# A change to a kernel

A Trainium2 kernel in raw Bass. Each change is traced through the code before it is run; then its result is given, and at the end why.

## The inputs

From the reference program:

~~~python
kernel_name = 'mk_adaln_ffn_d1_seqx_r2_9ae607'
~~~

The reference program's inputs, by name, type and shape:

~~~text
x: float32 [64, 128, 512]
itok_B_0_2: int32 [64]
L0_cond_W1: float32 [512, 128]
L0_cond_b1: float32 [128]
L0_cond_v: float32 [128]
L0_ffn_sim_matrix: float32 [512, 8]
L0_ffn_gates: float32 [8]
L0_ffn_q_proj: float32 [8, 512, 128]
L0_ffn_k_proj: float32 [8, 512, 128]
L0_ffn_v_proj: float32 [8, 512, 128]
L0_ffn_o_proj: float32 [8, 128, 512]
~~~

## The kernel

This version passes the check below. Parts that the changes do not touch are left out, as marked.

~~~python
import concourse.bass as bass
from concourse import mybir
from contextlib import ExitStack
class Tile:
    RING = 6
    def __init__(self, lap, c):
        self.lap, self.c = lap, c
    def back(self, d):
        return Tile(self.lap, self.c - d)
    @property
    def n(self):
        return self.lap * self.RING + self.c
    def slot(self, ring):
        return self.c % ring
    def turn(self, ring):
        return self.lap * (self.RING // ring) + self.c // ring
def routed_ffn_kernel(nc: bass.Bass, x, itok, W1, b1, v, sim, gates, wq, wk, wv, wo, out):
    fp32, fp16, i32 = mybir.dt.float32, mybir.dt.float16, mybir.dt.int32
    bf16 = mybir.dt.bfloat16
    ALU = mybir.AluOpType
    ACT = mybir.ActivationFunctionType
    AX = mybir.AxisListType
    B, S, C = x.shape
    P = 128
    A = W1.shape[1]
    E = sim.shape[1]
    D = wq.shape[2]
    NC = C // P
    D3 = 3 * D
    assert S == P and A == P and D == P
    EPS = 1e-12
    NEG = -1e30
    OFF = 1e9
    SX = 16.0
    SW = 64.0
    SA = 64.0
    ISQ = float(D) ** -0.5
    LAGS = (0, 1, 1, 2, 3, 4)
    LAG_M, LAG_A, LAG_O = LAGS[2], LAGS[4], LAGS[5]
    LOOP_FROM = Tile.RING + LAG_O + (B - LAG_O) % Tile.RING
    LAPS = (B - LOOP_FROM) // Tile.RING
    XR = Tile.RING
    assert XR == LAG_O + 2
    ctx = ExitStack()
    with ctx:
        def sb(name, shape, dt=fp32):
            return ctx.enter_context(nc.sbuf_tensor(name, shape, dt))
        def pb(name, shape, dt=fp32):
            return ctx.enter_context(nc.psum_tensor(name, shape, dt))
        def sem(name):
            return ctx.enter_context(nc.semaphore(name))
        ident = sb("ident", [P, P])
        ident16 = sb("ident16", [P, P], fp16)
        ones = sb("ones", [P, P])
        after_j = sb("after_j", [P, S])
        before_j = sb("before_j", [P, S])
# ... lines 57 to 62 left out
        NT = 5
# ... lines 64 to 70 left out
        v_wide = sb("v_wide", [P, P])
        sim_sb = sb("sim_sb", [P, NC, E])
        sim_sq = sb("sim_sq", [P, NC, E])
        sim_norm = sb("sim_norm", [P, E])
        sim_hl = sb("sim_hl", [P, NC, 2, E], fp16)
        halves = sb("halves", [P, E])
        bit_e = sb("bit_e", [P, E])
        ones16 = sb("ones16", [P, P], fp16)
        ones_bf = sb("ones_bf", [P, 1], bf16)
        zeros16 = sb("zeros16", [P, C], fp16)
        sig = sb("sig", [P, E])
        WR = 3
        w_raw = sb("w_raw", [P, WR, NC * D3])
        wo_raw = sb("wo_raw", [P, WR, C])
        w_hi = sb("w_hi", [P, E, NC, D3], fp16)
# ... lines 86 to 97 left out
        p1 = sb("p1", [P, S])
        sum1 = sb("sum1", [P, 2])
        p1T = sb("p1T", [P, S])
        PR = 3
        pool_hl = sb("pool_hl", [P, PR, 2, NC * S], fp16)
        pool_sq = sb("pool_sq", [P, NC, S])
        sq_hi = sb("sq_hi", [P, NC, S], bf16)
        sq_lo = sb("sq_lo", [P, NC, S], bf16)
        lg = sb("lg", [P, 2 * E + 1])
        lg_sum = sb("lg_sum", [P, E])
        norm = sb("norm", [P, 4])
        logit = sb("logit", [P, E])
        diff = sb("diff", [P, E, E])
        beats = sb("beats", [P, E, E])
# ... lines 112 to 138 left out
        ps_front = pb("ps_front", [P, 512])
# ... lines 140 to 150 left out
        sim_ss_copied = sem("sim_ss_copied")
        sim_norm_ready = sem("sim_norm_ready")
        gate_exp_ready = sem("gate_exp_ready")
        kinds_ready = sem("kinds_ready")
        W1_hi_ready = sem("W1_hi_ready")
        setup_done = sem("setup_done")
        w_hi_ready = sem("w_hi_ready")
        w_split = sem("w_split")
# ... lines 159 to 172 left out
        p1_ready = sem("p1_ready")
        p1T_ready = sem("p1T_ready")
        p1T_copied = sem("p1T_copied")
        pool_ready = sem("pool_ready")
        pool_hi_ready = sem("pool_hi_ready")
        pool_sq_ready = sem("pool_sq_ready")
        sq_hi_ready = sem("sq_hi_ready")
        sq_split = sem("sq_split")
        pool_split = sem("pool_split")
        lg_ready = sem("lg_ready")
        lg_copied = sem("lg_copied")
        route_steps = sem("route_steps")
        bit_steps = sem("bit_steps")
        chosen_ready = sem("chosen_ready")
# ... lines 187 to 209 left out
        ao_e_ready = sem("ao_e_ready")
        ao_hi_ready = sem("ao_hi_ready")
        ao_split = sem("ao_split")
        out_ready = sem("out_ready")
        y_ready = sem("y_ready")
        SMALL_DMAS = 6
        WEIGHT_PARTS = E // LAGS[3]
        def after(eng, semaphore, value):
            if not isinstance(value, int) or value > 0:
                eng.wait_ge(semaphore, value)
        def stages(lap, c, peeled):
            tiles = [Tile(lap, c - lag) for lag in LAGS]
            return [None if peeled and not 0 <= t.n < B else t for t in tiles]
        def slots(eng, one_slot, laps=LAPS):
            for c in range(LOOP_FROM):
                one_slot(*stages(0, c, True))
            with eng.Fori(0, laps) as lap:
                for u in range(Tile.RING):
                    one_slot(*stages(lap, LOOP_FROM + u, False))
            for c in range(LOOP_FROM, B + LAG_O - laps * Tile.RING):
                one_slot(*stages(laps, c, True))
        block = ctx.enter_context(nc.Block())
        @block.sync
        def _(sp):
            sp.dma_start(W1_raw[:], W1.rearrange("(c p) a -> p c a", p=P)).then_inc(small_in, 16)
            sp.dma_start(x_sb[:, 0, :], x[0, :, :]).then_inc(x_in[0], 16)
            sp.dma_start(sim_sb[:], sim.rearrange("(c p) e -> p c e", p=P)).then_inc(small_in, 16)
            sp.dma_start(b1_sb[:], b1.rearrange("(a o) -> a o", o=1)).then_inc(small_in, 16)
            sp.dma_start(v_sb[:], v.rearrange("(a o) -> a o", o=1)).then_inc(small_in, 16)
            sp.dma_start(itok_sb[:], itok.rearrange("(o b) -> o b", o=1).broadcast_to([P, B])).then_inc(small_in, 16)
            sp.dma_start(sig[:], gates.rearrange("(o e) -> o e", o=1).broadcast_to([P, E])).then_inc(small_in, 16)
            sp.dma_start(x_sb[:, 1, :], x[1, :, :]).then_inc(x_in[1], 16)
            for e in range(E):
                after(sp, w_split, e - WR + 1)
                raw = w_raw[:, e % WR, :].rearrange("p (c t d) -> p c t d", c=NC, t=3)
                for t, w in enumerate((wq, wk, wv)):
                    sp.dma_start(raw[:, :, t, :], w[e, :, :].rearrange("(c p) d -> p c d", p=P))\
                      .then_inc(w_in[e % WR], 16)
                sp.dma_start(wo_raw[:, e % WR, :], wo[e, :, :]).then_inc(w_in[e % WR], 16)
                if 2 <= e < XR:
                    sp.dma_start(x_sb[:, e, :], x[e, :, :]).then_inc(x_in[e], 16)
            def slot(F, R, M, Q, A_, O):
                ahead = F.back(-1) if F is not None else None
                if ahead is not None and not (isinstance(ahead.n, int) and (ahead.n < XR or ahead.n >= B)):
                    sp.dma_start(x_sb[:, ahead.slot(XR), :],
                                 x[bass.ds(ahead.n, 1), :, :].rearrange("o s c -> (o s) c"))\
                      .then_inc(x_in[ahead.slot(XR)], 16)
                if O is not None:
                    sp.wait_ge(y_ready, O.n + 1)
                    sp.dma_start(out[bass.ds(O.n, 1), :, :].rearrange("o s c -> (o s) c"),
                                 y_sb[:, O.slot(2), :]).then_inc(y_stored[O.slot(2)], 16)
            slots(sp, slot, LAPS - 1)
            for par in range(2):
                sp.wait_ge(y_stored[par], 16 * (B // 2))
        @block.gpsimd
        def _(pool):
            steps = [0]
            def link(ins):
                steps[0] += 1
                ins.then_inc(pool_setup, 1)
                pool.wait_ge(pool_setup, steps[0])
# ... lines 271 to 273 left out
            link(pool.tensor_copy(ident16[:], ident[:]))
            link(pool.memset(ones[:], 1.0))
            link(pool.memset(after_j[:], 0.0))
            link(pool.memset(before_j[:], 0.0))
# ... lines 278 to 288 left out
            link(pool.memset(halves[:], 0.5))
            for e in range(E):
                last = pool.memset(bit_e[:, e:e + 1], float(2 ** e))
            link(last)
            link(pool.memset(ones16[:], 1.0))
            link(pool.memset(zeros16[:], 0.0))
            link(pool.memset(ones_bf[:], 1.0))
            pool.iota(j_int[:], pattern=[[0, 1]], base=0, channel_multiplier=1).then_inc(consts_ready, 1)
            pool.wait_ge(sim_ss_copied, 1)
            pool.tensor_tensor(out=sim_norm[:], in0=sim_norm[:], in1=halves[:], op=ALU.pow).then_inc(sim_norm_ready, 1)
            pool.wait_ge(kinds_ready, 1)
            BIAS_STEPS = 5
            def slot(F, R, M, Q, A_, O):
                if R is not None:
                    pool.wait_ge(lg_copied, R.n + 1)
                    pool.tensor_tensor(out=norm[:, 0:1], in0=lg[:, 2 * E:2 * E + 1], in1=half[:], op=ALU.pow)\
                        .then_inc(norm_ready, 1)
                if F is None:
                    return
                kcol = kind[:, F.slot(XR), :]
                count = [0]
                def link(ins):
                    count[0] += 1
                    ins.then_inc(pool_steps, 1)
                    pool.wait_ge(pool_steps, F.n * BIAS_STEPS + count[0])
                after(pool, qkv_copied, F.n + 1 - XR)
                link(pool.tensor_copy(kcol, kinds[:, bass.ds(F.n, 1), :].rearrange("p o t -> p (o t)")))
                after(pool, max1_ready, F.n - 1)
                b = bias[:, F.slot(2), :]
                link(pool.tensor_tensor(out=b, in0=after_j[:], in1=kcol[:, 0:1].broadcast_to([P, S]), op=ALU.mult))
                link(pool.tensor_tensor(out=bias_tmp[:], in0=before_j[:], in1=kcol[:, 1:2].broadcast_to([P, S]), op=ALU.mult))
                link(pool.tensor_tensor(out=b, in0=b, in1=bias_tmp[:], op=ALU.add))
                link(pool.tensor_tensor(out=bias_tmp[:], in0=at_j[:], in1=kcol[:, 2:3].broadcast_to([P, S]), op=ALU.mult))
                pool.tensor_tensor(out=b, in0=b, in1=bias_tmp[:], op=ALU.add).then_inc(bias_ready, 1)
                assert count[0] == BIAS_STEPS
                pool.wait_ge(sq_hi_ready, F.n + 1)
                pool.tensor_tensor(out=sq_lo[:], in0=pool_sq[:], in1=sq_hi[:], op=ALU.subtract).then_inc(sq_split, 1)
            slots(pool, slot)
        @block.scalar
        def _(act):
            act.wait_ge(small_in, 16 * SMALL_DMAS)
            act.activation(W1_hi[:], W1_raw[:], ACT.Copy, scale=SW).then_inc(W1_hi_ready, 1)
            act.activation(sig[:], sig[:], ACT.Exp, scale=-1.0).then_inc(gate_exp_ready, 1)
            def weight_high(e):
                act.wait_ge(w_in[e % WR], 64 * (e // WR + 1))
                act.activation(w_hi[:, e, :, :].rearrange("p c n -> p (c n)"), w_raw[:, e % WR, :], ACT.Copy,
                               scale=SW)
                act.activation(wo_hi[:, e, :], wo_raw[:, e % WR, :], ACT.Copy, scale=SW).then_inc(w_hi_ready, 1)
            act.wait_ge(setup_done, 1)
            def weight_part(Q, F, part):
                if Q is None and F is not None:
                    weight_high(F.n * WEIGHT_PARTS + part)
            def slot(F, R, M, Q, A_, O):
                if F is not None:
                    act.wait_ge(xT_ready, F.n + 1)
                    act.activation(xT_hi[:], ps_tall[:], ACT.Copy, scale=SX).then_inc(xT_hi_ready, 1)
                weight_part(Q, F, 0)
                if F is not None:
                    act.wait_ge(h_ready, F.n + 1)
                    act.activation(h_sb[:], ps_front[:, 0:S], ACT.Tanh, bias=b1_sb[:], scale=1.0 / (SX * SW))\
                        .then_inc(tanh_done, 1)
                if A_ is not None:
                    act.wait_ge(qkT_ready, A_.n + 1)
                    act.activation(qkT[:].rearrange("p t s -> p (t s)"), ps_attn[:, 0:2 * S], ACT.Copy)\
                        .then_inc(qkT_copied, 1)
                if R is not None:
                    act.wait_ge(masked_ready, R.n + 1)
                    act.activation(rexp[:], masked[:], ACT.Exp, bias=best[:, 2:3], accum_out=rsum[:, 0:1])\
                        .then_inc(rexp_done, 1)
                if F is not None:
                    act.wait_ge(max1_ready, F.n + 1)
                    act.activation(p1[:], s1[:], ACT.Exp, bias=m1[:], accum_out=sum1[:, 0:1])\
                        .then_inc(exp1_done, 1)
                if A_ is not None:
                    act.wait_ge(max2_ready, A_.n + 1)
                    act.activation(p2[:], s2[:], ACT.Exp, bias=m2[:], accum_out=sum2[:, 0:1])\
                        .then_inc(exp2_done, 1)
                if M is not None:
                    act.wait_ge(mask_ready, M.n + 1)
                    after(act, pooled_e_ready, M.n * E)
                    act.activation(mask_wide[:].rearrange("p e s -> p (e s)"),
                                   ps_wide[:].rearrange("p h n -> p (h n)"), ACT.Copy).then_inc(mask_copied, 1)
                weight_part(Q, F, 1)
                weight_part(Q, F, 2)
                if F is not None:
                    act.wait_ge(p1T_ready, F.n + 1)
                    act.activation(p1T[:], ps_front[:, 0:S], ACT.Copy).then_inc(p1T_copied, 1)
                if A_ is not None:
                    act.wait_ge(p2T_ready, A_.n + 1)
                    act.activation(p2T[:], ps_attn[:, 0:S], ACT.Copy).then_inc(p2T_copied, 1)
                weight_part(Q, F, 3)
                if F is not None:
                    act.wait_ge(pool_ready, F.n + 1)
                    after(act, pooled_e_ready, (F.n + 1 - PR) * E)
                    act.activation(pool_hl[:, F.slot(PR), 0, :], ps_tall[:].rearrange("p c s -> p (c s)"), ACT.Copy,
                                   scale=SX).then_inc(pool_hi_ready, 1)
                    after(act, sq_split, F.n)
                    act.activation(pool_sq[:], ps_tall[:], ACT.Square).then_inc(pool_sq_ready, 1)
                    after(act, lg_ready, F.n)
                    act.wait_ge(pool_sq_ready, F.n + 1)
                    act.activation(sq_hi[:], pool_sq[:], ACT.Copy).then_inc(sq_hi_ready, 1)
                if A_ is not None:
                    act.wait_ge(ao_ready, A_.n + 1)
                    act.activation(aoT[:], ps_attn[:, 0:S], ACT.Copy).then_inc(ao_copied, 1)
                    act.wait_ge(ao_e_ready, A_.n + 1)
                    act.activation(ao_hi[:, A_.slot(2), :, :], ao_e[:], ACT.Copy).then_inc(ao_hi_ready, 1)
                if Q is not None:
                    act.wait_ge(qkv_ready, Q.n + 1)
                    act.activation(qkv[:], ps_qkv[Q.slot(2)][:, 0:D3], ACT.Identity, scale=kind[:, Q.slot(XR), 4:5])\
                        .then_inc(qkv_copied, 1)
            slots(act, slot)
        @block.vector
        def _(dve):
            steps = [0]
            def link(ins):
                steps[0] += 1
                ins.then_inc(dve_setup, 1)
                dve.wait_ge(dve_setup, steps[0])
            dve.wait_ge(small_in, 16 * SMALL_DMAS)
            dve.tensor_tensor(out=sim_sq[:], in0=sim_sb[:], in1=sim_sb[:], op=ALU.mult).then_inc(sim_sq_ready, 1)
            dve.wait_ge(W1_hi_ready, 1)
            dve.scalar_tensor_tensor(out=W1_lo[:], in0=W1_raw[:], scalar=SW, in1=W1_hi[:], op0=ALU.mult,
                                     op1=ALU.subtract)
            dve.wait_ge(consts_ready, 1)
            dve.tensor_scalar(v_wide[:], ones[:], v_sb[:], None, ALU.mult)
            link(dve.tensor_copy(counts[:, 0:1], j_int[:]))
            link(dve.tensor_scalar(counts[:, 1:2], counts[:, 0:1], -1.0, float(S), ALU.mult, ALU.add))
            link(dve.tensor_scalar(counts[:, 0:1], counts[:, 0:1], 1.0, None, ALU.add))
            link(dve.memset(counts[:, 2:3], float(S - 1)))
            link(dve.reciprocal(counts[:], counts[:]))
            link(dve.tensor_copy(kinds_tmp[:], itok_sb[:]))
            link(dve.tensor_scalar(kinds[:, :, 0], kinds_tmp[:], 0.0, None, ALU.is_equal))
            link(dve.tensor_scalar(kinds[:, :, 1], kinds_tmp[:], 1.0, None, ALU.is_equal))
            link(dve.tensor_tensor(out=kinds[:, :, 2], in0=kinds[:, :, 0], in1=kinds[:, :, 1], op=ALU.add))
            link(dve.tensor_scalar(kinds[:, :, 2], kinds[:, :, 2], -1.0, 1.0, ALU.mult, ALU.add))
            link(dve.tensor_scalar(kinds[:, :, 3], kinds[:, :, 0], counts[:, 0:1], None, ALU.mult))
            link(dve.scalar_tensor_tensor(out=kinds_tmp[:], in0=kinds[:, :, 1], scalar=counts[:, 1:2],
                                          in1=kinds[:, :, 3], op0=ALU.mult, op1=ALU.add))
            link(dve.scalar_tensor_tensor(out=kinds[:, :, 3], in0=kinds[:, :, 2], scalar=counts[:, 2:3],
                                          in1=kinds_tmp[:], op0=ALU.mult, op1=ALU.add))
            dve.tensor_scalar(kinds[:, :, 4], kinds[:, :, 3], 1.0 / (SX * SW), None, ALU.mult)\
               .then_inc(kinds_ready, 1)
            dve.wait_ge(sim_ss_ready, 1)
            dve.tensor_copy(sim_norm[:], ps_front[:, 0:E]).then_inc(sim_ss_copied, 1)
            dve.wait_ge(sim_norm_ready, 1)
            link(dve.tensor_scalar(sim_norm[:], sim_norm[:], EPS, None, ALU.max))
            link(dve.reciprocal(sim_norm[:], sim_norm[:]))
            for c in range(NC):
                last = dve.tensor_tensor(out=sim_sb[:, c, :], in0=sim_sb[:, c, :], in1=sim_norm[:], op=ALU.mult)
            link(last)
            link(dve.tensor_scalar(sim_sb[:], sim_sb[:], SW, None, ALU.mult))
            link(dve.tensor_copy(sim_hl[:, :, 0, :], sim_sb[:]))
            link(dve.tensor_tensor(out=sim_hl[:, :, 1, :], in0=sim_sb[:], in1=sim_hl[:, :, 0, :], op=ALU.subtract))
            dve.wait_ge(gate_exp_ready, 1)
            link(dve.tensor_scalar(sig[:], sig[:], 1.0, None, ALU.add))
            dve.reciprocal(sig[:], sig[:]).then_inc(setup_done, 1)
            dve.wait_ge(setup_done, 1)
            def weight_low(e):
                dve.wait_ge(w_hi_ready, e + 1)
                dve.scalar_tensor_tensor(out=w_lo[:, e, :, :].rearrange("p c n -> p (c n)"),
                                         in0=w_raw[:, e % WR, :], scalar=SW,
                                         in1=w_hi[:, e, :, :].rearrange("p c n -> p (c n)"),
                                         op0=ALU.mult, op1=ALU.subtract)
                dve.scalar_tensor_tensor(out=wo_lo[:, e, :], in0=wo_raw[:, e % WR, :], scalar=SW,
                                         in1=wo_hi[:, e, :], op0=ALU.mult, op1=ALU.subtract).then_inc(w_split, 1)
            def weight_part(Q, F, part):
                if Q is None and F is not None:
                    weight_low(F.n * WEIGHT_PARTS + part)
            FRONT_STEPS, ATTN_STEPS, BIT_STEPS, ROUTE_STEPS = 2, 2, 1, 11
            class Steps:
                def __init__(self, semaphore, tile, per_tile):
                    self.semaphore, self.tile, self.per_tile, self.count = semaphore, tile, per_tile, 0
                def mark(self, ins):
                    self.count += 1
                    assert self.count <= self.per_tile
                    ins.then_inc(self.semaphore, 1)
                def wait(self):
                    dve.wait_ge(self.semaphore, self.tile.n * self.per_tile + self.count)
            def mask_experts(M, first, end):
                if M is None:
                    return
                for e in range(first, end):
                    if e == 0:
                        dve.wait_ge(mask_copied, M.n + 1)
                        after(dve, qkv_ready, M.n - 1)
                    dve.tensor_tensor(
                        out=pooled_e[:, M.slot(2), e, :, :].rearrange("p h (c s) -> p (h c) s", s=S),
                        in0=pool_hl[:, M.slot(PR), :, :].rearrange("p h (c s) -> p (h c) s", s=S),
                        in1=mask_wide[:, e:e + 1, :].broadcast_to([P, 2 * NC, S]),
                        op=ALU.mult).then_inc(pooled_e_ready, 1)
            def expert_bits(M):
                if M is None:
                    return
                steps = Steps(bit_steps, M, BIT_STEPS)
                dve.wait_ge(counts_ready, M.n + 1)
# ... lines 484 to 486 left out
                with nc.allow_low_precision("small integers"):
                    dve.tensor_reduce(out=active_bits[:, M.slot(XR):M.slot(XR) + 1], in_=active[:], axis=AX.X,
                                      op=ALU.add).then_inc(bits_ready, 1)
            def xT_low(F):
                dve.wait_ge(xT_hi_ready, F.n + 1)
                dve.scalar_tensor_tensor(out=xT_lo[:], in0=ps_tall[:], scalar=SX, in1=xT_hi[:],
                                         op0=ALU.mult, op1=ALU.subtract).then_inc(xT_split, 1)
            def masked_scores(F, A_):
                if F is not None:
# ... lines 496 to 513 left out
            def normalise(F, A_):
                if F is not None:
                    front = Steps(front_steps, F, FRONT_STEPS)
                    front.count = 1
                    dve.wait_ge(exp1_done, F.n + 1)
                    front.mark(dve.reciprocal(sum1[:, 1:2], sum1[:, 0:1]))
                if A_ is not None:
                    attn = Steps(attn_steps, A_, ATTN_STEPS)
                    attn.count = 1
                    dve.wait_ge(exp2_done, A_.n + 1)
                    attn.mark(dve.reciprocal(sum2[:, 1:2], sum2[:, 0:1]))
                if F is not None:
                    front.wait()
                    dve.tensor_scalar(p1[:], p1[:], sum1[:, 1:2], None, ALU.mult).then_inc(p1_ready, 1)
                if A_ is not None:
                    attn.wait()
                    dve.tensor_scalar(p2[:], p2[:], sum2[:, 1:2], None, ALU.mult).then_inc(p2_ready, 1)
            def pooled_low(F):
                dve.wait_ge(pool_sq_ready, F.n + 1)
                dve.scalar_tensor_tensor(out=pool_hl[:, F.slot(PR), 1, :],
                                         in0=ps_tall[:].rearrange("p c s -> p (c s)"), scalar=SX,
                                         in1=pool_hl[:, F.slot(PR), 0, :], op0=ALU.mult, op1=ALU.subtract)\
                   .then_inc(pool_split, 1)
            def weighted_attention(A_):
                dve.wait_ge(weight_wide_ready, A_.n + 1)
                dve.wait_ge(ao_copied, A_.n + 1)
                dve.tensor_tensor(out=ao_e[:], in0=ps_wide[:].rearrange("p h (e s) -> p (h e) s", s=S),
                                  in1=aoT[:].rearrange("p (o s) -> p o s", o=1).broadcast_to([P, E, S]),
                                  op=ALU.mult).then_inc(ao_e_ready, 1)
            def weighted_low(A_):
                dve.wait_ge(ao_hi_ready, A_.n + 1)
                dve.tensor_tensor(out=ao_lo[:, A_.slot(2), :, :], in0=ao_e[:], in1=ao_hi[:, A_.slot(2), :, :],
                                  op=ALU.subtract).then_inc(ao_split, 1)
            def add_x(O):
                dve.wait_ge(out_ready, O.n + 1)
                after(dve, y_stored[O.slot(2)], 16 * O.turn(2))
                dve.scalar_tensor_tensor(out=y_sb[:, O.slot(2), :], in0=ps_out[:], scalar=1.0 / (SA * SW),
                                         in1=x_sb[:, O.slot(XR), :], op0=ALU.mult, op1=ALU.add)\
                   .then_inc(y_ready, 1)
            class Router:
                def __init__(self, R):
                    self.R = R
                    self.steps = Steps(route_steps, R, ROUTE_STEPS)
                    self.mask, self.w_hi, self.w_lo = (route[:, R.slot(XR), i, :] for i in range(3))
                def take_products(self):
                    dve.wait_ge(lg_ready, self.R.n + 1)
                    dve.tensor_copy(lg[:], ps_front[:, 0:2 * E + 1]).then_inc(lg_copied, 1)
                def guarded_norm(self):
                    dve.wait_ge(norm_ready, self.R.n + 1)
                    self.steps.mark(dve.tensor_scalar(norm[:, 1:2], norm[:, 0:1], kind[:, self.R.slot(XR), 3:4], EPS,
                                                      ALU.mult, ALU.max))
                def inverse_norm(self):
                    self.steps.wait()
                    self.steps.mark(dve.reciprocal(norm[:, 2:3], norm[:, 1:2]))
                def join_parts(self):
                    dve.tensor_tensor(out=lg_sum[:], in0=lg[:, 0:E], in1=lg[:, E:2 * E], op=ALU.add)
                def logit_scale(self):
                    self.steps.wait()
                    self.steps.mark(dve.tensor_scalar(norm[:, 3:4], norm[:, 2:3], kind[:, self.R.slot(XR), 4:5], None,
                                                      ALU.mult))
                def logits(self):
                    self.steps.wait()
                    self.steps.mark(dve.scalar_tensor_tensor(out=logit[:], in0=lg_sum[:], scalar=norm[:, 3:4],
                                                             in1=sig[:], op0=ALU.mult, op1=ALU.subtract))
# ... lines 578 to 585 left out
                def comparisons(self):
                    self.steps.wait()
                    dve.tensor_tensor(out=beats[:], in0=diff[:], in1=tie[:], op=ALU.is_gt)
                    dve.tensor_scalar(best[:, 2:3], best[:, 0:1], -1.0, 0.0, ALU.mult, ALU.min)
                    self.steps.mark(dve.tensor_scalar(best[:, 1:2], best[:, 0:1], 0.0, None, ALU.is_le))
                def ranks(self):
                    self.steps.wait()
                    self.steps.mark(dve.tensor_reduce(out=rank[:], in_=beats[:], axis=AX.X, op=ALU.add))
                def two_best(self):
                    self.steps.wait()
                    self.steps.mark(dve.tensor_scalar(top2[:], rank[:], 2.0, best[:, 1:2], ALU.is_lt, ALU.mult))
                def set_mask(self):
                    self.steps.wait()
                    dve.tensor_tensor(out=self.mask, in0=top2[:], in1=positive[:], op=ALU.max)\
                       .then_inc(chosen_ready, 1)
                def gate(self):
                    dve.wait_ge(chosen_ready, self.R.n + 1)
                    dve.scalar_tensor_tensor(out=gated[:], in0=logit[:], scalar=0.0, in1=self.mask,
                                             op0=ALU.max, op1=ALU.mult)
                    self.steps.mark(dve.tensor_scalar(masked[:], self.mask, -1.0, OFF, ALU.add, ALU.mult))
                def masked_logits(self):
                    self.steps.wait()
                    dve.tensor_tensor(out=masked[:], in0=masked[:], in1=gated[:], op=ALU.add)\
                       .then_inc(masked_ready, 1)
                def inverse_sum(self):
                    dve.wait_ge(rexp_done, self.R.n + 1)
                    self.steps.mark(dve.reciprocal(rsum[:, 1:2], rsum[:, 0:1]))
                def weights(self):
                    self.steps.wait()
                    dve.tensor_scalar(rw[:], rexp[:], rsum[:, 1:2], SA, ALU.mult, ALU.mult)
                    self.steps.mark(dve.tensor_scalar(self.w_hi, rexp[:], rsum[:, 1:2], SA, ALU.mult, ALU.mult))
                def weights_low(self):
                    self.steps.wait()
                    dve.tensor_tensor(out=self.w_lo, in0=rw[:], in1=self.w_hi, op=ALU.subtract)\
                       .then_inc(route_ready, 1)
                    assert self.steps.count == ROUTE_STEPS
            def slot(F, R, M, Q, A_, O):
                def run(step, tile):
                    if tile is not None:
                        step(tile)
                router = Router(R) if R is not None else None
                def route_step(step):
                    if router is not None:
                        step(router)
                run(xT_low, F)
                route_step(Router.take_products)
                weight_part(Q, F, 0)
                mask_experts(Q, 6, 7)
                route_step(Router.guarded_norm)
                for step in (Router.inverse_norm, Router.join_parts, Router.logit_scale, Router.logits, Router.differences,
                             Router.comparisons, Router.ranks, Router.two_best, Router.set_mask, Router.gate,
                             Router.masked_logits):
                    route_step(step)
                mask_experts(Q, 7, 8)
                masked_scores(F, A_)
                route_step(Router.inverse_sum)
                normalise(F, A_)
                route_step(Router.weights)
                weight_part(Q, F, 1)
                weight_part(Q, F, 2)
                mask_experts(M, 0, 1)
                route_step(Router.weights_low)
                mask_experts(M, 1, 6)
                weight_part(Q, F, 3)
                run(pooled_low, F)
                run(expert_bits, M)
                run(weighted_attention, A_)
                run(add_x, O)
                run(weighted_low, A_)
            slots(dve, slot)
        @block.tensor
        def _(pe):
            pe.wait_ge(consts_ready, 1)
            pe.wait_ge(sim_sq_ready, 1)
            for c in range(NC):
                last = pe.matmul(ps_front[:, 0:E], ones[:], sim_sq[:, c, :], start=(c == 0), stop=(c == NC - 1))
            last.then_inc(sim_ss_ready, 1)
            pe.wait_ge(setup_done, 1)
            def transpose_x(F):
                after(pe, pool_split, F.n)
                pe.wait_ge(x_in[F.slot(XR)], 16 * F.turn(XR) + 16)
                for c in range(NC):
                    last = pe.transpose(ps_tall[:, c, :], x_sb[:, F.slot(XR), c * P:(c + 1) * P], ident[:])
                last.then_inc(xT_ready, 1)
            def split_products(psum, pairs, semaphore):
                for i, (left, right) in enumerate(pairs):
                    last = pe.matmul(psum, left, right, start=(i == 0), stop=(i == len(pairs) - 1))
                last.then_inc(semaphore, 1)
            def hidden(F):
                after(pe, lg_copied, F.n)
                pe.wait_ge(xT_split, F.n + 1)
                split_products(ps_front[:, 0:S],
                               [(w[:, c, :], t[:, c, :]) for c in range(NC)
                                for w, t in ((W1_hi, xT_hi), (W1_hi, xT_lo), (W1_lo, xT_hi))], h_ready)
            def scores(F):
                pe.wait_ge(tanh_done, F.n + 1)
                pe.matmul(ps_front[:, 0:S], v_wide[:], h_sb[:], start=True, stop=True).then_inc(score_ready, 1)
            def transpose_p1(F):
                pe.wait_ge(p1_ready, F.n + 1)
                pe.transpose(ps_front[:, 0:S], p1[:], ident[:]).then_inc(p1T_ready, 1)
            def pooling(F):
                pe.wait_ge(p1T_copied, F.n + 1)
                for c in range(NC):
                    last = pe.matmul(ps_tall[:, c, :], x_sb[:, F.slot(XR), c * P:(c + 1) * P], p1T[:],
                                     start=True, stop=True)
                last.then_inc(pool_ready, 1)
            def router_products(R):
                pe.wait_ge(pool_split, R.n + 1)
                pe.wait_ge(sq_split, R.n + 1)
                after(pe, bits_ready, R.n)
                hi = pool_hl[:, R.slot(PR), 0, :].rearrange("p (c s) -> p c s", c=NC)
                lo = pool_hl[:, R.slot(PR), 1, :].rearrange("p (c s) -> p c s", c=NC)
                for c in range(NC):
                    pe.matmul(ps_front[:, 0:2 * E], hi[:, c, :], sim_hl[:, c, :, :].rearrange("p h e -> p (h e)"),
                              start=(c == 0), stop=False)
                    pe.matmul(ps_front[:, 0:E], lo[:, c, :], sim_hl[:, c, 0, :], start=False, stop=(c == NC - 1))
                for c in range(NC):
                    pe.matmul(ps_front[:, 2 * E:2 * E + 1], sq_hi[:, c, :], ones_bf[:], start=(c == 0), stop=False)
                    last = pe.matmul(ps_front[:, 2 * E:2 * E + 1], sq_lo[:, c, :], ones_bf[:], start=False,
                                     stop=(c == NC - 1))
                last.then_inc(lg_ready, 1)
            def widen_mask(M):
                pe.wait_ge(chosen_ready, M.n + 1)
                after(pe, ao_e_ready, M.n - (LAG_A - LAG_M))
                for e in range(E):
                    last = pe.matmul(ps_wide[:, e // 4, (e % 4) * S:(e % 4 + 1) * S],
                                     route[:, M.slot(XR), 0, e:e + 1].broadcast_to([P, P]), ident16[:],
                                     start=True, stop=True)
                last.then_inc(mask_ready, 1)
            def count_tokens(M, F):
                if F is not None:
                    pe.wait_ge(p1T_copied, F.n + 1)
                pe.matmul(ps_front[:, 0:E], ones16[:], route[:, M.slot(XR), 0, :], start=True, stop=True)\
                  .then_inc(counts_ready, 1)
            def widen_weights(A_, M):
# ... lines 721 to 723 left out
                for e in range(E):
                    for h in (1, 2):
                        last = pe.matmul(ps_wide[:, e // 4, (e % 4) * S:(e % 4 + 1) * S],
                                         route[:, A_.slot(XR), h, e:e + 1].broadcast_to([P, P]), ident16[:],
                                         start=(h == 1), stop=(h == 2))
                last.then_inc(weight_wide_ready, 1)
            def load_bits(tile):
                pe.wait_ge(bits_ready, tile.n + 1)
                pe.sem_inc(bits_seen, 1)
                return pe.value_load(active_bits[0:1, tile.slot(XR):tile.slot(XR) + 1])
            def close_bank(psum, semaphore):
                pe.matmul(psum[:, 0:2], zeros16[:, 0:P], zeros16[:, 0:2], start=False, stop=True).then_inc(semaphore, 1)
            def sum_products(psum, products, e, bits):
                if e == 0:
                    pe.matmul(psum, *products[0], start=True, stop=False)
                    products = products[1:]
                with pe.If((bits & (1 << e)) != 0):
                    for a, b in products:
                        pe.matmul(psum, a, b, start=False, stop=False)
# ... lines 743 to 752 left out
            def transpose_qk(A_):
                pe.wait_ge(qkv_copied, A_.n + 1)
                pe.transpose(ps_attn[:, 0:S], qkv[:, 0:D], ident[:])
                pe.transpose(ps_attn[:, S:2 * S], qkv[:, D:2 * D], ident[:]).then_inc(qkT_ready, 1)
            def attention_scores(A_):
                pe.wait_ge(qkT_copied, A_.n + 1)
                pe.matmul(ps_attn[:, 0:S], qkT[:, 0, :], qkT[:, 1, :], start=True, stop=True).then_inc(s2_ready, 1)
            def transpose_p2(A_):
                pe.wait_ge(p2_ready, A_.n + 1)
                pe.transpose(ps_attn[:, 0:S], p2[:], ident[:]).then_inc(p2T_ready, 1)
            def attention_output(A_):
                pe.wait_ge(p2T_copied, A_.n + 1)
                pe.matmul(ps_attn[:, 0:S], qkv[:, 2 * D:D3], p2T[:], start=True, stop=True).then_inc(ao_ready, 1)
            def out_expert(O, e, bits):
                if e == 0:
# ... lines 768 to 772 left out
            def slot(F, R, M, Q, A_, O):
                def q(*experts):
                    for e in experts if Q is not None else ():
                        qkv_expert(Q, e, q_bits)
                def o(*experts):
                    for e in experts if O is not None else ():
                        out_expert(O, e, o_bits)
                def run(step, tile, *more):
                    if tile is not None:
                        step(tile, *more)
                if O is not None:
                    o_bits = load_bits(O)
                run(transpose_x, F)
                if Q is not None:
                    q_bits = load_bits(Q)
                run(router_products, R)
                q(0, 1)
                o(0)
                run(hidden, F)
                run(transpose_qk, A_)
                o(1, 2)
                q(2)
                run(scores, F)
                run(attention_scores, A_)
                q(3)
                run(widen_mask, M)
                q(4)
                o(3, 4)
                run(transpose_p1, F)
                run(transpose_p2, A_)
                run(widen_weights, A_, M)
                o(5)
                run(pooling, F)
                run(attention_output, A_)
                run(count_tokens, M, F)
                o(6, 7)
                if O is not None:
                    close_bank(ps_out[:], out_ready)
                q(5, 6, 7)
                if Q is not None:
                    close_bank(ps_qkv[Q.slot(2)][:, 0:D3], qkv_ready)
            slots(pe, slot)
_INS = ['x', 'itok_B_0_2', 'L0_cond_W1', 'L0_cond_b1', 'L0_cond_v', 'L0_ffn_sim_matrix', 'L0_ffn_gates',
        'L0_ffn_q_proj', 'L0_ffn_k_proj', 'L0_ffn_v_proj', 'L0_ffn_o_proj']
def kernel(**inputs):
    import numpy as _np
    import concourse.bacc as _bacc
    from concourse import mybir as _mybir
    from concourse.bass_utils import run_bass_kernel_spmd as _run
    nc = _bacc.Bacc("TRN2", target_bir_lowering=False, num_devices=1)
    arrays, args = {}, []
    for name in _INS:
        a = _np.ascontiguousarray(inputs[name])
        arrays[f"in_{name}_dram"] = a
        args.append(nc.dram_tensor(f"in_{name}_dram", a.shape, _mybir.dt.from_np(a.dtype), kind="ExternalInput").ap())
    shape = inputs['x'].shape
    args.append(nc.dram_tensor("out_0_dram", shape, _mybir.dt.float32, kind="ExternalOutput").ap())
    routed_ffn_kernel(nc, *args)
    r = _run(nc, [arrays], core_ids=[0])
    return r.results[0]["out_0_dram"]
~~~

## The check

Each version is built for the chip and then run in the instruction-level simulator with its race detector on. The run must end, and the outputs must be finite and agree with the reference within bounds. A version can fail by a data race, a semaphore race, a deadlock, NaN or inf, wrong values, a read of memory that it has not written, or a refusal by the build. The simulator fills memory that was never written with NaN and refuses most reads of bytes that still belong to an earlier tile.

## Change 1, to the kernel above

~~~diff
--- before.py
+++ after.py
@@ -16,7 +16,6 @@
         return self.lap * (self.RING // ring) + self.c // ring
 def routed_ffn_kernel(nc: bass.Bass, x, itok, W1, b1, v, sim, gates, wq, wk, wv, wo, out):
     fp32, fp16, i32 = mybir.dt.float32, mybir.dt.float16, mybir.dt.int32
-    bf16 = mybir.dt.bfloat16
     ALU = mybir.AluOpType
     ACT = mybir.ActivationFunctionType
     AX = mybir.AxisListType
@@ -76,7 +75,6 @@
         halves = sb("halves", [P, E])
         bit_e = sb("bit_e", [P, E])
         ones16 = sb("ones16", [P, P], fp16)
-        ones_bf = sb("ones_bf", [P, 1], bf16)
         zeros16 = sb("zeros16", [P, C], fp16)
         sig = sb("sig", [P, E])
         WR = 3
@@ -101,8 +99,8 @@
         PR = 3
         pool_hl = sb("pool_hl", [P, PR, 2, NC * S], fp16)
         pool_sq = sb("pool_sq", [P, NC, S])
-        sq_hi = sb("sq_hi", [P, NC, S], bf16)
-        sq_lo = sb("sq_lo", [P, NC, S], bf16)
+        sq_half = sb("sq_half", [P, 2, S])
+        sq_sum = sb("sq_sum", [P, S])
         lg = sb("lg", [P, 2 * E + 1])
         lg_sum = sb("lg_sum", [P, E])
         norm = sb("norm", [P, 4])
@@ -176,8 +174,8 @@
         pool_ready = sem("pool_ready")
         pool_hi_ready = sem("pool_hi_ready")
         pool_sq_ready = sem("pool_sq_ready")
-        sq_hi_ready = sem("sq_hi_ready")
-        sq_split = sem("sq_split")
+        sq_halved = sem("sq_halved")
+        sq_summed = sem("sq_summed")
         pool_split = sem("pool_split")
         lg_ready = sem("lg_ready")
         lg_copied = sem("lg_copied")
@@ -213,10 +211,17 @@
         out_ready = sem("out_ready")
         y_ready = sem("y_ready")
         SMALL_DMAS = 6
-        WEIGHT_PARTS = E // LAGS[3]
+        HIGH_DUE = ((2, 0, 1, 1), (1, 0, 0, 1), (1, 1, 0, 0))
+        LOW_DUE = ((1, 1, 0, 1), (1, 1, 0, 0), (1, 1, 1, 0))
+        assert sum(sum(row) for row in HIGH_DUE) == sum(sum(row) for row in LOW_DUE) == E
         def after(eng, semaphore, value):
             if not isinstance(value, int) or value > 0:
                 eng.wait_ge(semaphore, value)
+        def due(table, F, part):
+            if F is None or not isinstance(F.n, int) or F.n >= len(table):
+                return range(0)
+            first = sum(sum(row) for row in table[:F.n]) + sum(table[F.n][:part])
+            return range(first, first + table[F.n][part])
         def stages(lap, c, peeled):
             tiles = [Tile(lap, c - lag) for lag in LAGS]
             return [None if peeled and not 0 <= t.n < B else t for t in tiles]
@@ -292,7 +297,6 @@
             link(last)
             link(pool.memset(ones16[:], 1.0))
             link(pool.memset(zeros16[:], 0.0))
-            link(pool.memset(ones_bf[:], 1.0))
             pool.iota(j_int[:], pattern=[[0, 1]], base=0, channel_multiplier=1).then_inc(consts_ready, 1)
             pool.wait_ge(sim_ss_copied, 1)
             pool.tensor_tensor(out=sim_norm[:], in0=sim_norm[:], in1=halves[:], op=ALU.pow).then_inc(sim_norm_ready, 1)
@@ -321,8 +325,13 @@
                 link(pool.tensor_tensor(out=bias_tmp[:], in0=at_j[:], in1=kcol[:, 2:3].broadcast_to([P, S]), op=ALU.mult))
                 pool.tensor_tensor(out=b, in0=b, in1=bias_tmp[:], op=ALU.add).then_inc(bias_ready, 1)
                 assert count[0] == BIAS_STEPS
-                pool.wait_ge(sq_hi_ready, F.n + 1)
-                pool.tensor_tensor(out=sq_lo[:], in0=pool_sq[:], in1=sq_hi[:], op=ALU.subtract).then_inc(sq_split, 1)
+                pool.wait_ge(pool_sq_ready, F.n + 1)
+                pool.tensor_tensor(out=sq_half[:], in0=pool_sq[:, 0:2, :], in1=pool_sq[:, 2:4, :], op=ALU.add)\
+                    .then_inc(sq_halved, 1)
+                pool.wait_ge(sq_halved, F.n + 1)
+                after(pool, lg_ready, F.n)
+                pool.tensor_tensor(out=sq_sum[:], in0=sq_half[:, 0, :], in1=sq_half[:, 1, :], op=ALU.add)\
+                    .then_inc(sq_summed, 1)
             slots(pool, slot)
         @block.scalar
         def _(act):
@@ -334,15 +343,14 @@
                 act.activation(w_hi[:, e, :, :].rearrange("p c n -> p (c n)"), w_raw[:, e % WR, :], ACT.Copy,
                                scale=SW)
                 act.activation(wo_hi[:, e, :], wo_raw[:, e % WR, :], ACT.Copy, scale=SW).then_inc(w_hi_ready, 1)
-            act.wait_ge(setup_done, 1)
-            def weight_part(Q, F, part):
-                if Q is None and F is not None:
-                    weight_high(F.n * WEIGHT_PARTS + part)
+            def prepare_weights(F, part):
+                for e in due(HIGH_DUE, F, part):
+                    weight_high(e)
             def slot(F, R, M, Q, A_, O):
                 if F is not None:
                     act.wait_ge(xT_ready, F.n + 1)
                     act.activation(xT_hi[:], ps_tall[:], ACT.Copy, scale=SX).then_inc(xT_hi_ready, 1)
-                weight_part(Q, F, 0)
+                prepare_weights(F, 0)
                 if F is not None:
                     act.wait_ge(h_ready, F.n + 1)
                     act.activation(h_sb[:], ps_front[:, 0:S], ACT.Tanh, bias=b1_sb[:], scale=1.0 / (SX * SW))\
@@ -368,30 +376,27 @@
                     after(act, pooled_e_ready, M.n * E)
                     act.activation(mask_wide[:].rearrange("p e s -> p (e s)"),
                                    ps_wide[:].rearrange("p h n -> p (h n)"), ACT.Copy).then_inc(mask_copied, 1)
-                weight_part(Q, F, 1)
-                weight_part(Q, F, 2)
+                prepare_weights(F, 1)
                 if F is not None:
                     act.wait_ge(p1T_ready, F.n + 1)
                     act.activation(p1T[:], ps_front[:, 0:S], ACT.Copy).then_inc(p1T_copied, 1)
                 if A_ is not None:
                     act.wait_ge(p2T_ready, A_.n + 1)
                     act.activation(p2T[:], ps_attn[:, 0:S], ACT.Copy).then_inc(p2T_copied, 1)
-                weight_part(Q, F, 3)
+                prepare_weights(F, 2)
                 if F is not None:
                     act.wait_ge(pool_ready, F.n + 1)
                     after(act, pooled_e_ready, (F.n + 1 - PR) * E)
                     act.activation(pool_hl[:, F.slot(PR), 0, :], ps_tall[:].rearrange("p c s -> p (c s)"), ACT.Copy,
                                    scale=SX).then_inc(pool_hi_ready, 1)
-                    after(act, sq_split, F.n)
+                    after(act, sq_summed, F.n)
                     act.activation(pool_sq[:], ps_tall[:], ACT.Square).then_inc(pool_sq_ready, 1)
-                    after(act, lg_ready, F.n)
-                    act.wait_ge(pool_sq_ready, F.n + 1)
-                    act.activation(sq_hi[:], pool_sq[:], ACT.Copy).then_inc(sq_hi_ready, 1)
                 if A_ is not None:
                     act.wait_ge(ao_ready, A_.n + 1)
                     act.activation(aoT[:], ps_attn[:, 0:S], ACT.Copy).then_inc(ao_copied, 1)
                     act.wait_ge(ao_e_ready, A_.n + 1)
                     act.activation(ao_hi[:, A_.slot(2), :, :], ao_e[:], ACT.Copy).then_inc(ao_hi_ready, 1)
+                prepare_weights(F, 3)
                 if Q is not None:
                     act.wait_ge(qkv_ready, Q.n + 1)
                     act.activation(qkv[:], ps_qkv[Q.slot(2)][:, 0:D3], ACT.Identity, scale=kind[:, Q.slot(XR), 4:5])\
@@ -430,19 +435,19 @@
                .then_inc(kinds_ready, 1)
             dve.wait_ge(sim_ss_ready, 1)
             dve.tensor_copy(sim_norm[:], ps_front[:, 0:E]).then_inc(sim_ss_copied, 1)
-            dve.wait_ge(sim_norm_ready, 1)
-            link(dve.tensor_scalar(sim_norm[:], sim_norm[:], EPS, None, ALU.max))
-            link(dve.reciprocal(sim_norm[:], sim_norm[:]))
-            for c in range(NC):
-                last = dve.tensor_tensor(out=sim_sb[:, c, :], in0=sim_sb[:, c, :], in1=sim_norm[:], op=ALU.mult)
-            link(last)
-            link(dve.tensor_scalar(sim_sb[:], sim_sb[:], SW, None, ALU.mult))
-            link(dve.tensor_copy(sim_hl[:, :, 0, :], sim_sb[:]))
-            link(dve.tensor_tensor(out=sim_hl[:, :, 1, :], in0=sim_sb[:], in1=sim_hl[:, :, 0, :], op=ALU.subtract))
-            dve.wait_ge(gate_exp_ready, 1)
-            link(dve.tensor_scalar(sig[:], sig[:], 1.0, None, ALU.add))
-            dve.reciprocal(sig[:], sig[:]).then_inc(setup_done, 1)
-            dve.wait_ge(setup_done, 1)
+            def router_columns():
+                dve.wait_ge(sim_norm_ready, 1)
+                link(dve.tensor_scalar(sim_norm[:], sim_norm[:], EPS, None, ALU.max))
+                link(dve.reciprocal(sim_norm[:], sim_norm[:]))
+                for c in range(NC):
+                    last = dve.tensor_tensor(out=sim_sb[:, c, :], in0=sim_sb[:, c, :], in1=sim_norm[:], op=ALU.mult)
+                link(last)
+                link(dve.tensor_scalar(sim_sb[:], sim_sb[:], SW, None, ALU.mult))
+                link(dve.tensor_copy(sim_hl[:, :, 0, :], sim_sb[:]))
+                link(dve.tensor_tensor(out=sim_hl[:, :, 1, :], in0=sim_sb[:], in1=sim_hl[:, :, 0, :], op=ALU.subtract))
+                dve.wait_ge(gate_exp_ready, 1)
+                link(dve.tensor_scalar(sig[:], sig[:], 1.0, None, ALU.add))
+                dve.reciprocal(sig[:], sig[:]).then_inc(setup_done, 1)
             def weight_low(e):
                 dve.wait_ge(w_hi_ready, e + 1)
                 dve.scalar_tensor_tensor(out=w_lo[:, e, :, :].rearrange("p c n -> p (c n)"),
@@ -451,9 +456,9 @@
                                          op0=ALU.mult, op1=ALU.subtract)
                 dve.scalar_tensor_tensor(out=wo_lo[:, e, :], in0=wo_raw[:, e % WR, :], scalar=SW,
                                          in1=wo_hi[:, e, :], op0=ALU.mult, op1=ALU.subtract).then_inc(w_split, 1)
-            def weight_part(Q, F, part):
-                if Q is None and F is not None:
-                    weight_low(F.n * WEIGHT_PARTS + part)
+            def prepare_weights(F, part):
+                for e in due(LOW_DUE, F, part):
+                    weight_low(e)
             FRONT_STEPS, ATTN_STEPS, BIT_STEPS, ROUTE_STEPS = 2, 2, 1, 11
             class Steps:
                 def __init__(self, semaphore, tile, per_tile):
@@ -629,7 +634,9 @@
                         step(router)
                 run(xT_low, F)
                 route_step(Router.take_products)
-                weight_part(Q, F, 0)
+                prepare_weights(F, 0)
+                if R is None:
+                    router_columns()
                 mask_experts(Q, 6, 7)
                 route_step(Router.guarded_norm)
                 for step in (Router.inverse_norm, Router.join_parts, Router.logit_scale, Router.logits, Router.differences,
@@ -641,12 +648,12 @@
                 route_step(Router.inverse_sum)
                 normalise(F, A_)
                 route_step(Router.weights)
-                weight_part(Q, F, 1)
-                weight_part(Q, F, 2)
+                prepare_weights(F, 1)
+                prepare_weights(F, 2)
                 mask_experts(M, 0, 1)
                 route_step(Router.weights_low)
                 mask_experts(M, 1, 6)
-                weight_part(Q, F, 3)
+                prepare_weights(F, 3)
                 run(pooled_low, F)
                 run(expert_bits, M)
                 run(weighted_attention, A_)
@@ -660,7 +667,7 @@
             for c in range(NC):
                 last = pe.matmul(ps_front[:, 0:E], ones[:], sim_sq[:, c, :], start=(c == 0), stop=(c == NC - 1))
             last.then_inc(sim_ss_ready, 1)
-            pe.wait_ge(setup_done, 1)
+            pe.wait_ge(sim_ss_copied, 1)
             def transpose_x(F):
                 after(pe, pool_split, F.n)
                 pe.wait_ge(x_in[F.slot(XR)], 16 * F.turn(XR) + 16)
@@ -691,7 +698,8 @@
                 last.then_inc(pool_ready, 1)
             def router_products(R):
                 pe.wait_ge(pool_split, R.n + 1)
-                pe.wait_ge(sq_split, R.n + 1)
+                if isinstance(R.n, int) and R.n == 0:
+                    pe.wait_ge(setup_done, 1)
                 after(pe, bits_ready, R.n)
                 hi = pool_hl[:, R.slot(PR), 0, :].rearrange("p (c s) -> p c s", c=NC)
                 lo = pool_hl[:, R.slot(PR), 1, :].rearrange("p (c s) -> p c s", c=NC)
@@ -699,11 +707,9 @@
                     pe.matmul(ps_front[:, 0:2 * E], hi[:, c, :], sim_hl[:, c, :, :].rearrange("p h e -> p (h e)"),
                               start=(c == 0), stop=False)
                     pe.matmul(ps_front[:, 0:E], lo[:, c, :], sim_hl[:, c, 0, :], start=False, stop=(c == NC - 1))
-                for c in range(NC):
-                    pe.matmul(ps_front[:, 2 * E:2 * E + 1], sq_hi[:, c, :], ones_bf[:], start=(c == 0), stop=False)
-                    last = pe.matmul(ps_front[:, 2 * E:2 * E + 1], sq_lo[:, c, :], ones_bf[:], start=False,
-                                     stop=(c == NC - 1))
-                last.then_inc(lg_ready, 1)
+                pe.wait_ge(sq_summed, R.n + 1)
+                pe.matmul(ps_front[:, 2 * E:2 * E + 1], sq_sum[:], ones[:, 0:1], start=True, stop=True)\
+                  .then_inc(lg_ready, 1)
             def widen_mask(M):
                 pe.wait_ge(chosen_ready, M.n + 1)
                 after(pe, ao_e_ready, M.n - (LAG_A - LAG_M))
@@ -795,20 +801,20 @@
                 run(scores, F)
                 run(attention_scores, A_)
                 q(3)
+                o(3)
                 run(widen_mask, M)
-                q(4)
-                o(3, 4)
+                q(4, 5)
+                o(4)
                 run(transpose_p1, F)
                 run(transpose_p2, A_)
                 run(widen_weights, A_, M)
-                o(5)
                 run(pooling, F)
                 run(attention_output, A_)
                 run(count_tokens, M, F)
-                o(6, 7)
+                o(5, 6, 7)
                 if O is not None:
                     close_bank(ps_out[:], out_ready)
-                q(5, 6, 7)
+                q(6, 7)
                 if Q is not None:
                     close_bank(ps_qkv[Q.slot(2)][:, 0:D3], qkv_ready)
             slots(pe, slot)
~~~

### Trace

1. The diff, in order.
- `bf16`, `ones_bf`, `sq_hi`, `sq_lo` go. `sq_half` [P,2,S] and `sq_sum` [P,S], both fp32, come in.
- `sq_hi_ready`/`sq_split` become `sq_halved`/`sq_summed`.
- `HIGH_DUE`, `LOW_DUE` and `due` replace `WEIGHT_PARTS`.
- Pool: two adds replace one subtract.
- ACT: the `setup_done` wait is dropped, weight preparation is moved, and the `sq_hi` cast is dropped.
- DVE: the setup tail becomes `router_columns()`, called in `slot` under `if R is None`. Its own `setup_done` wait goes.
- PE: startup waits `sim_ss_copied`; `router_products` waits `setup_done` at R.n = 0 and `sq_summed` before one fp32 matmul into `ps_front[:, 2E]`; experts are reordered.

2. Squares, memory. ACT's tile n square waits `sq_summed` >= n. Pool's halving of tile n-1 ended before Pool passed `sq_halved` >= n, so `pool_sq` is free. Pool halves tile n after `pool_sq_ready` >= n+1, which follows `sq_summed` >= n, so the previous read of `sq_half` is over. The second add has its own wait on `sq_halved`, as the Trainium skill's GPSIMD page asks for cross-core cases. `sq_sum` is rewritten after `lg_ready` >= n, when PE has read tile n-1. Closed.

3. Squares, values. `sq_half` adds chunks 0+2 and 1+3; `sq_sum` adds the two halves. The matmul of `sq_sum[:]` by `ones[:, 0:1]` sums the partitions and gives [S,1], which is the old quantity. Both operands are fp32 in SBUF. `start=True` on column 2E clears bits of the whole bank on those quadrants by the skill's PSUM page, but the 0:2E products are all issued before it and nothing accumulates there afterwards. Closed.

4. ACT and DVE on `ps_tall`. `pooled_low` waits `pool_sq_ready`, raised by ACT's last read of that bank for the tile. The removed cast only touched SBUF. No bank conflict.

5. Startup of PE. Does `sim_ss_copied` cover what `setup_done` did? It frees `ps_front` from DVE's read. `W1_lo` and `v_wide` are earlier DVE writes, covered by `xT_split` before `hidden`. `W1_hi` was waited for by DVE before that. `sim_hl` is covered by the R.n = 0 wait. `sig` is first read in `logits` of R = 0, after DVE waits `lg_ready` >= 1, which PE raises after `setup_done`. Closed.

6. Weights, run by hand.
- ACT high: slot 0 does 0,1 (part 0), 2 (part 2), 3 (part 3); slot 1 does 4 (part 0), 5 (part 3); slot 2 does 6, 7 (parts 0, 1).
- DVE low: slot 0 does 0, 1, 2 (parts 0, 1, 3); slot 1 does 3, 4 (parts 0, 1); slot 2 does 5, 6, 7 (parts 0, 1, 2).
- High(3) needs `w_split` >= 1, from slot 0 part 0. High(4) needs 2, from slot 0 part 1. High(5) needs 3, from slot 0. High(6) and high(7) need 4 and 5, from slot 1.
- Low(2) needs `w_hi_ready` 3, raised in ACT's part 2 before `pool_hl`. Low(7) needs high(7), which sits behind `mask_ready`; PE issues `widen_mask` before `q(4, 5)`.
- SP's last weight wait is `w_split` >= 5, met in slot 1, before its first output store is due.
No cycle in these.

7. PE uses the weights of tile Q = 0 in slot 2. `q(4, 5)` comes after low(5) can run, and `q(6, 7)` after PE has issued what low(6) and low(7) need. Whether `qkv_expert` waits on `w_split` per expert stands in the omitted lines. `out_expert`, `widen_weights`, `masked_scores`, `differences` and part of `expert_bits` are also left out. No finding rests on them.

8. Expert order. `q` runs 0,1 / 2 / 3 / 4,5 / 6,7; `o` runs 0 / 1,2 / 3 / 4 / 5,6,7. Each set is 0..7 once, ascending, with `close_bank` last. For Q, experts 0..5 were masked in the previous slot; 6 and 7 are masked in this one, by steps that do not need `q(6, 7)`. Closed.

9. `due` and the loop. In the loop `F.n` is symbolic and the range is empty; in the tail F is None or its n is at least 3. Closed.

10. `if R is None: router_columns()`. In which slots is R None? `stages` returns None when `peeled and not 0 <= t.n < B`. At c = 0, R.n = -1, which is the intended call. The last peeled range ends at absolute slot B + LAG_O - 1 = B+3. There R.n = slot - 1, so slots B+1, B+2, B+3 give B, B+1, B+2, all None. The function runs four times, not once.

11. Can the extra calls hang or race? `steps` keeps counting in Python through unrolled slots, so the `dve_setup` targets stay right. `sim_norm_ready` and `gate_exp_ready` are still at least 1. The last PE read of `sim_hl` is tile B-1 in slot B, and DVE has passed `lg_ready` >= B. `sig` was last read by DVE itself in slot B, followed by waits. `setup_done` rises to 4 after its only wait is long past. No hang or race.

12. What do the extra calls compute? Let s be the raw `sim`, n the column norm, SW = 64.
- Call 1: `sim_norm` = 1/n, `sim_sb` = 64 s/n.
- Call 2: the reciprocal flips `sim_norm` to n; `sim_sb` = 64·64·s = 4096 s.
- Call 3: `sim_norm` = 1/n; `sim_sb` = 262144 s/n.
- Call 4: `sim_norm` = n; `sim_sb` = 64^4 s, about 1.68e7 s.
`tensor_copy(sim_hl[:, :, 0, :], sim_sb[:])` casts this to fp16, whose largest value is 65504. Any |s| above about 0.0039 overflows to inf. The next `tensor_tensor` reads that inf and writes another of opposite sign. Call 3 overflows already if some s/n exceeds 0.25.

13. Does this reach `out`? No router follows slot B, and `sim_hl`, `sim_sb`, `sig` have no later reader but `router_columns`. The stored outputs remain right. The inf arises on the way, in instructions that execute, and depends on the scale of `sim`, which is not printed; ordinary weights exceed 0.0039.

14. Weighing. The squares, the startup waits and the weight tables close on printed waits. The open place is the `w_split` wait in the omitted `qkv_expert`. The one fault the printed lines show on every schedule is the triple repeat of `router_columns` in the tail, with fp16 overflow at the fourth call. The forecast is a non-finite value on the way; a pass remains quite possible, since the overflow stays in dead data.

Verdict before the run: it produces NaN or inf (chance of passing: 46 in 100).

### Result

The version produced NaN or inf.

~~~text
NonfiniteError: sim_hl has 4075 nonfinite elements, 99.4873046875%
~~~

## Trying a fix

Steps 10 and 12 found this fault. The 4096 elements implied by 4075 and 99.487% fit one half of `sim_hl`, P·NC·E with NC = 4 and E = 8, so call 4's fp16 copy overflowed. The guard has to select slot 0 alone.

~~~diff
--- before.py
+++ after.py
@@ -636,5 +636,5 @@
                 route_step(Router.take_products)
                 prepare_weights(F, 0)
-                if R is None:
+                if R is None and F is not None:
                     router_columns()
                 mask_experts(Q, 6, 7)
~~~

Only slot 0 has a tile F and no tile R. In the tail F is None from slot B on, so slots B+1 to B+3 no longer call `router_columns`, and `sim_hl` keeps its first finite values. `setup_done` ends at 1, which is all that its wait needs. No count or space total changes. The remaining risk is a race or wrong value that this early stop hid, perhaps around the left-out weight waits; it looks small. Chance of passing: 91 in 100.

The patched version passed the check.

The run confirms that no non-finite value or other failure is left; the patched version was not run on a chip. The patch cures the fault, adds no order and gives up no part of the change. The cause's "so call 4's fp16 copy overflowed" is firmer than the message: it names no call, and call 2 would overflow too if |s| were above about 16. Call 4 is the likely one. The try's "No count or space total changes" is not exact either: against change 1, `setup_done` ends at 1 instead of 4 and `dve_setup` gets 21 fewer increments, seven for each call left out; the targets of the waits on `dve_setup` are counted along with the calls, so no wait lacks them.

## Why change 1 failed

The deciding rule comes from the code: `stages` returns None for a tile past the last one as well as for one before the first, so `if R is None` holds in the fill and in the drain. A setup step that scales `sim_sb` in place must run once. Before the change the same lines stood ahead of `slots(dve, slot)`, outside every slot. On a chip the infs would lie in `sim_hl` after its last reader outside `router_columns`, which is `router_products` of tile B-1, so by the code the output stays right and only the checker objects (not run).

The trace in hindsight. The forecast was right. Steps 10 and 12 decided it, and both hold: four calls, and `sim_sb` followed to 64^4·s and the fp16 cast. The result settles the doubt in steps 13 and 14: infs in dead data that `router_columns` itself reads back count, and the check stopped there. Step 7 left the `w_split` wait in `qkv_expert` open; no finding rested on it, and the patched version passed with those lines untouched. The runs showed no second fault.

To carry over. When one-time setup that updates buffers in place moves into a pipelined slot under a "stage is None" guard, list every slot where that stage is None, the drain included, and work out what a second call writes and reads back, even if nobody else reads it.
